# A change to a kernel

A Trainium2 kernel in raw Bass. Each change is traced through the code before it is run; then its result is given, and at the end why.

## The inputs

The reference program's inputs, by name, type and shape:

~~~text
x: float32 [64, 64, 1024]
itok_B_78_3631: int32 [64]
L0_cond_log_dt: float32 [64]
L0_cond_C: float32 [64, 64, 2]
L0_cond_log_A_real: float32 [64, 64]
L0_cond_A_imag: float32 [64, 64]
L0_cond_D: float32 [64]
L0_ffn_w_gate: float32 [2752, 1024]
L0_ffn_w_up: float32 [2752, 1024]
L0_ffn_w_down: float32 [1024, 2752]
~~~

## The kernel

This version passes the check below. Parts that the changes do not touch are left out, as marked.

~~~python
import math
from contextlib import ExitStack
import concourse.bass as bass
from concourse import mybir
ALU = mybir.AluOpType
ACT = mybir.ActivationFunctionType
F32 = mybir.dt.float32
F32R = mybir.dt.float32r
BF16 = mybir.dt.bfloat16
I32 = mybir.dt.int32
X = mybir.AxisListType.X
P = 128
QMAX = 127.0
S_MIN = 1e-8
ROUND = 1.5 * 2.0**23
TURN_RAD = 6.283185
def split_dims(x_shape, gate_shape):
    B, H, L = x_shape
    F = gate_shape[0]
    return dict(
        B=B, H=H, L=L, F=F,
        C=L // P,
        TILES=B * H // P,
        FC=-(-F // P),
        KROW=L + P,
    )
def unit_slot(d, par, u):
    start = par * (2 * d["F"] - 2 * d["L"]) + u * d["L"]
    return slice(start, start + d["L"])
def reduce_turns(dve, tick, phase, angle, turns, bound):
# ... lines 31 to 34 left out
    tick(dve.tensor_scalar(turns, angle, 1.0 / (2 * math.pi), ROUND, ALU.mult, ALU.add))
    tick(dve.tensor_scalar(turns, turns, ROUND, None, ALU.subtract))
# ... lines 37 to 43 left out
def load_rows(sp, x, x_bufs, x_loaded, i, par, B):
    for hh in range(2):
        sp.dma_start(x_bufs[par][hh * B:(hh + 1) * B, :],
                     x[:, bass.ds(2 * i + hh, 1), :].squeeze(1)).then_inc(x_loaded[par], 16)
def long_filters(nc, ctx, d, banks, log_dt, C, log_A_real, A_imag, D, lengths, k_rev, ident, ones, identb, rounder, mask, scratch,
                 x, w_gate, w_up, w_f32, toep, x_bufs, t_loaded, x_loaded, w_loaded):
    H, B, L, NC = d["H"], d["B"], d["L"], d["C"]
    N = log_A_real.shape[1]
    H2 = H // 2
    R = 32
# ... lines 54 to 64 left out
    def sem(name):
        return ctx.enter_context(nc.semaphore(name))
# ... lines 67 to 81 left out
    last_one = sb([1, R])
# ... lines 83 to 89 left out
    ps_cols = banks[7][:, 0:4 * H2].rearrange("p (k h) -> p k h", k=4)
    HB = 512 // R
    ps_k = [banks[b][0:R, :].rearrange("p (a r) -> p a r", a=HB) for b in (6, 5, 4, 3)]
# ... lines 93 to 109 left out
    halves = [slice(0, HB), slice(HB, 2 * HB)]
    assert H2 == 2 * HB
    powers = power[:].unsqueeze(2).to_broadcast([P, 2, H2, R])
    def over(k):
        return cols[:, k, :].unsqueeze(2).to_broadcast([P, H2, R])
# ... lines 115 to 120 left out
    def on_sync(sp):
# ... lines 122 to 126 left out
        sp.dma_start(len_i[:], lengths.rearrange("(a b) -> a b", a=1).to_broadcast([P, B])).then_inc(len_loaded, 16)
        for i in range(2):
            load_rows(sp, x, x_bufs, x_loaded, i, i, B)
        for i in range(2):
            for g, w in enumerate((w_gate, w_up)):
                sp.dma_start(w_f32[:, unit_slot(d, i, g)], w[i * P:(i + 1) * P, :]).then_inc(w_loaded[2 * i + g], 16)
        sp.wait_ge(consts_ready, 1)
        sp.dma_start(k_rev[:, L:L + P], zeros[:]).then_inc(k_stored, 16)
        for b in range(len(ps_k)):
# ... lines 136 to 141 left out
            first = b // 2 * HB
            heads = k_rev[2 * first + b % 2:2 * (first + HB):2, 0:L]
            sp.dma_start(heads.rearrange("a (q r) -> q a r", r=R),
                         k_sb[:, b % 2, first:first + HB]).then_inc(k_stored, 16)
        sp.wait_ge(k_stored, 16 + 16 * len(ps_k))
    def on_vector(dve):
# ... lines 148 to 153 left out
        tick(dve.tensor_scalar(e_n[:], logs[:], 1.0 / ln2, ROUND, ALU.mult, ALU.add))
        tick(dve.tensor_scalar(e_n[:], e_n[:], ROUND, None, ALU.subtract))
# ... lines 156 to 168 left out
        for hp in range(2):
            half = slice(hp * N, hp * N + N)
# ... lines 171 to 181 left out
        tick(dve.tensor_tensor(mask[:], len_f[:].unsqueeze(1).to_broadcast([P, NC, B]),
                               place_f[:].unsqueeze(2).to_broadcast([P, NC, B]), ALU.is_gt))
# ... lines 184 to 213 left out
        for half, hs in enumerate(halves):
            for kind in range(2):
                tick(dve.tensor_tensor(phase[:, kind, hs], over(1)[:, hs], powers[:, kind, hs], ALU.mult))
            tick(dve.tensor_scalar(turns[:, :, hs], phase[:, :, hs], ROUND, ROUND, ALU.add, ALU.subtract))
            tick(dve.tensor_tensor(phase[:, :, hs], phase[:, :, hs], turns[:, :, hs], ALU.subtract))
            reached["phase", half] = count[0]
        for half, hs in enumerate(halves):
# ... lines 221 to 223 left out
            tick(dve.scalar_tensor_tensor(out=co, in0=co, scalar=0.5, in1=de, op0=ALU.subtract, op1=ALU.mult))
# ... lines 225 to 230 left out
            tick(dve.tensor_tensor(high_re[:, hs], t1, t0, ALU.subtract))
# ... lines 232 to 235 left out
    def on_gpsimd(pool):
        pool.memset(ident[:], 0.0).then_inc(const_step, 1)
        pool.memset(last_one[:], 0.0).then_inc(const_step, 1)
# ... lines 239 to 241 left out
        pool.memset(rounder[:], ROUND)
# ... lines 243 to 246 left out
        pool.affine_select(out=ident[:], in_=ident[:], compare_op=ALU.not_equal, fill=1.0, base=0,
                           pattern=[[-1, P]], channel_multiplier=1).then_inc(const_step, 1)
        pool.affine_select(out=last_one[:], in_=last_one[:], compare_op=ALU.not_equal, fill=1.0,
                           base=-(R - 1), pattern=[[1, R]], channel_multiplier=0).then_inc(const_step, 1)
        pool.wait_ge(const_step, 3)
        pool.tensor_copy(identb[:], ident[:]).then_inc(consts_ready, 1)
# ... lines 253 to 262 left out
        pool.tensor_tensor(s(W_IM), s(W_IM), s(C1), ALU.subtract).then_inc(pool_small, 1)
    def on_scalar(act):
# ... lines 265 to 271 left out
        for half, hs in enumerate(halves):
# ... lines 273 to 278 left out
    def copy_filters(act, half):
        for b in (2 * half, 2 * half + 1):
            act.wait_ge(dve_step, reached["tables", half])
            act.wait_ge(k_done, b + 1)
            first = b // 2 * HB
            act.activation(k_sb[:, b % 2, first:first + HB, :], ps_k[b][:], ACT.Copy).then_inc(k_copied, 1)
    def on_tensor(pe):
        pe.wait_ge(consts_ready, 1)
        pe.wait_ge(dve_step, reached["small"])
        for k, src in enumerate((A, FRAC, CT_RE, CT_IM)):
            last = pe.transpose(ps_cols[:, k, :], s(src), ident[0:H2, 0:H2])
        last.then_inc(cols_done, 1)
        for b in range(len(ps_k)):
            hp, first = b % 2, b // 2 * HB
            pe.matmul(ps_k[b][:], last_one[:], d_rows[0:1, hp, first:first + HB, :], start=True, stop=False,
                      skip_group_check=True).then_inc(d_added, 1)
        make_filters(pe, 0)
    def make_filters(pe, half):
        first = half * HB
        pe.wait_ge(dve_step, reached["tables", half])
        pe.wait_ge(d_added, 2 * half + 2)
        last = [None, None]
        for j in range(HB):
            for hp in range(2):
                rows = slice(N * hp, N * hp + N)
                pe.matmul(ps_k[2 * half + hp][:, j, :], high_re[rows, first + j, :], cosine[rows, 1, first + j, :],
                          start=False, stop=False, skip_group_check=True)
            for hp in range(2):
                rows = slice(N * hp, N * hp + N)
                last[hp] = pe.matmul(ps_k[2 * half + hp][:, j, :], high_im[rows, first + j, :],
                                     sine[rows, 1, first + j, :], start=False, stop=True, skip_group_check=True)
        for hp in range(2):
            last[hp].then_inc(k_done, 1)
    return dict(sync=on_sync, vector=on_vector, gpsimd=on_gpsimd, scalar=on_scalar, tensor=on_tensor,
                copy_filters=copy_filters, make_filters=make_filters, k_copied=k_copied, k_stored=k_stored)
def convolve_and_pack(nc, ctx, d, banks, filters, x, w_gate, w_up, w_down, k_rev, xq_dram, s_dram, ident, ones, identb, rounder, mask,
                      wgu, wd, sx_all, w_f32, toep, u, tail, x_bufs, t_loaded, x_loaded, w_loaded):
    B, H, L, F, NC, TILES, FC, KROW = (d[k] for k in ("B", "H", "L", "F", "C", "TILES", "FC", "KROW"))
    GU_ITERS = FC
    DOWN_TILES = L // P
    DOWN_FIRST = GU_ITERS + 1
    WEIGHT_ITERS = DOWN_FIRST + DOWN_TILES
    GU_UNITS = 2 * GU_ITERS
    BATCHES = -(-FC // NC)
    assert WEIGHT_ITERS <= TILES and BATCHES == 3 and F % 64 == 0 and FC % 2 == 0
    def sb(name, shape, dt=F32):
        return ctx.enter_context(nc.sbuf_tensor(name, shape, dt))
    def sem(name):
        return ctx.enter_context(nc.semaphore(name))
    w_int = sb("w_int", [P, FC * P], BF16)
    w_inv = sb("w_inv", [P, 2, 2])
    w_max = sb("w_max", [P, 2])
    w_s = sb("w_s", [P, 2])
    s_cols = sb("s_cols", [P, GU_UNITS + DOWN_TILES])
    s_rows = sb("s_rows", [GU_UNITS + DOWN_TILES, P])
    y = tail[:, 0:2 * L].rearrange("p (k c h b) -> p k c h b", k=2, c=NC, h=2)
    xq = tail[:, 2 * L:2 * L + L // 2].bitcast(BF16).rearrange("p (c t) -> p c t", c=NC)
    y_max, diag = tail[:, 5 * L // 2:5 * L // 2 + P], tail[:, 5 * L // 2 + P:5 * L // 2 + 2 * P]
    t_max = sb("t_max", [P, 1])
    t_s = sb("t_s", [P, 1])
    t_inv = sb("t_inv", [P, 1])
    ps_x = banks[0:2]
# ... lines 341 to 346 stand in the diff
    u_done = sem("u_done")
    conv_done = sem("conv_done")
    y_masked = sem("y_masked")
    y_max_done = sem("y_max_done")
    max_turned = sem("max_turned")
    scale_step = sem("scale_step")
    diag_ready = sem("diag_ready")
    inv_spread = sem("inv_spread")
# ... lines 355 to 361 stand in the diff
    w_int_ready = sem("w_int_ready")
    w_turned = sem("w_turned")
    w_placed = sem("w_placed")
    s_turned = sem("s_turned")
    s_copied = sem("s_copied")
    s_stored = sem("s_stored")
    def row_of(i):
        return min(P * i, F - P) if isinstance(i, int) else P * i
    stage = ["gu"]
    def gate_stage(i):
        return i < GU_ITERS if isinstance(i, int) else stage[0] == "gu"
    def has(i, end):
        return not isinstance(i, int) or i < end
# ... lines 375 to 378 left out
    def down_half(par):
        return slice(down_slot(par) * F, (down_slot(par) + 1) * F)
    def down_stage(i):
        return DOWN_FIRST <= i < WEIGHT_ITERS if isinstance(i, int) else stage[0] == "down"
    def weight_turn(i):
        return i if gate_stage(i) else i - (DOWN_FIRST - GU_ITERS)
    def down_cols(k):
        return slice(k * L, min(F, (k + 1) * L))
    def turn_cols(k):
        return slice(k * L, min(FC * P, (k + 1) * L))
    def pieces(i, k):
        return 2 * i + k if gate_stage(i) else BATCHES * i + (GU_UNITS - BATCHES * DOWN_FIRST) + k
    def run(eng, body, between=lambda: None):
        body(0, 0)
        body(1, 1)
        stage[0] = "gu"
        with eng.Fori(2, GU_ITERS - 5, 2) as i:
            body(i, 0)
            body(i + 1, 1)
        for i in range(GU_ITERS - 4, DOWN_FIRST):
            body(i, i % 2)
        between()
        stage[0] = "down"
        with eng.Fori(DOWN_FIRST, WEIGHT_ITERS - 3, 2) as i:
            body(i, DOWN_FIRST % 2)
            body(i + 1, 1 - DOWN_FIRST % 2)
        for i in range(WEIGHT_ITERS - 2, TILES):
            body(i, i % 2)
    def on_sync(sp):
        def load_t(i, par, hh):
            load_toeplitz(sp, k_rev, toep, t_loaded, i, par, hh, L, KROW)
        def load_x(i, par):
            load_rows(sp, x, x_bufs, x_loaded, i, par, B)
        def load_gu(i, par, u):
            sp.dma_start(w_f32[:, slot(par, u)], (w_gate, w_up)[u][bass.ds(row_of(i), P), :]).then_inc(
                w_loaded[2 * par + u], 16)
        def load_down(i, par):
            sp.dma_start(w_f32[:, down_half(par)],
                         w_down[bass.ds((i - DOWN_FIRST) * P, P), :]).then_inc(down_loaded[down_slot(par)], 16)
        def body(i, par):
            if gate_stage(i):
# ... lines 420 to 433 stand in the diff
            if isinstance(i, int) and GU_ITERS - 2 <= i < GU_ITERS:
# ... lines 435 to 451 stand in the diff
            if has(i, TILES - 2):
                sp.wait_ge(conv_done, 2 * i + 2)
                load_t(i + 2, par, 1)
            if isinstance(i, int) and i == TILES - 1:
                store_xq(i)
        def store_xq(i):
            sp.wait_ge(xq_ready, i + 1)
            sp.dma_start(xq_dram[bass.ds(i, 1), :, :].squeeze(0), xq[:].rearrange("p c t -> p (c t)")).then_inc(xq_stored, 16)
        def store_scales(part):
            sp.wait_ge(s_copied, part + 1)
            full = FC - 1
            if part == 0:
                for g in range(2):
                    sp.dma_start(s_dram[g, 0:full * P].rearrange("(t p) -> t p", p=P),
                                 s_rows[g * FC:g * FC + full, :]).then_inc(s_stored, 16)
                    sp.dma_start(s_dram[g, full * P:F].rearrange("(a p) -> a p", a=1),
                                 s_rows[g * FC + full:(g + 1) * FC, P - (F - full * P):P]).then_inc(s_stored, 16)
                sp.wait_ge(s_stored, 64)
            else:
                sp.dma_start(s_dram[2, 0:L].rearrange("(t p) -> t p", p=P),
                             s_rows[0:DOWN_TILES, :]).then_inc(s_stored, 16)
# ... lines 473 to 479 stand in the diff
                pool.wait_ge(w_rounded, 2 * i + k + 1)
                src, out = w_f32[:, slot(par, k)][:, ::-1], w_int[:, k * L:(k + 1) * L]
            else:
                pool.wait_ge(w_rounded, i + GU_UNITS - DOWN_FIRST + 1)
                cols = down_cols(k)
                src, out = w_f32[:, down_half(par)][:, cols], w_int[:, cols]
            if turned is not None:
                pool.wait_ge(w_turned, turned)
            if not gate_stage(i) and k == BATCHES - 1:
                pool.tensor_tensor(w_int[:, F:FC * P], w_f32[:, down_half(par)][:, F - (FC * P - F):F],
                                   rounder[:].to_broadcast([P, FC * P - F]), ALU.subtract)
            pool.tensor_tensor(out, src, rounder[:].to_broadcast([P, out.shape[1]]),
                               ALU.subtract).then_inc(w_int_ready, 1)
        unround(0, 0, 0, None)
        def body(i, par):
            if gate_stage(i):
                unround(i, par, 1, pieces(i, 1) - 1 if not isinstance(i, int) or i >= 1 else None)
            elif down_stage(i):
                unround(i, par, 2, pieces(i, 0))
            if not gate_stage(i) and has(i, WEIGHT_ITERS - 1):
                unround(i + 1, 1 - par, 0, pieces(i, 0) + 1 if down_stage(i) else GU_UNITS)
            if gate_stage(i) and has(i, GU_ITERS - 1):
                unround(i + 1, 1 - par, 0, pieces(i, 0) + 1)
            if not gate_stage(i) and has(i, WEIGHT_ITERS - 1):
                unround(i + 1, 1 - par, 1, pieces(i, 1) + 1 if down_stage(i) else GU_UNITS)
        run(pool, body)
    def on_scalar(act):
        def take_u(i, par, k):
            half = slice(k * NC // 2, (k + 1) * NC // 2)
            act.wait_ge(x_turned, 2 * i + k + 1)
            if not isinstance(i, int) or i >= 2:
                act.wait_ge(conv_done, 2 * i - 2)
            act.activation(u[:, par, :, half, :], ps_x[k][:].rearrange("p (c h b) -> p h c b", h=2, b=B),
                           ACT.Copy).then_inc(u_done, 1)
        def round_gu(i, par, u):
            act.wait_ge(w_inv_ready, i + 1)
            cols = slot(par, u)
            act.activation(w_f32[:, cols], w_f32[:, cols], ACT.Copy, scale=w_inv[:, par, u:u + 1],
                           bias=ROUND).then_inc(w_rounded, 1)
        def round_down(i, par):
            act.wait_ge(w_inv_ready, weight_turn(i) + 1)
            cols = down_half(par)
            act.activation(w_f32[:, cols], w_f32[:, cols], ACT.Copy, scale=w_inv[:, par, 0:1],
                           bias=ROUND).then_inc(w_rounded, 1)
        def place_w(i, par, k):
            if isinstance(i, int) and i == 0 and k == 0:
                act.wait_ge(k_stored, 80)
            act.wait_ge(w_turned, pieces(i, k) + 1)
            if gate_stage(i):
                dst = wgu[:, :, bass.ds(row_of(i) + k * F, P)]
                act.activation(dst, ps_w[k][:], ACT.Copy).then_inc(w_placed, 1)
                return
            bank = ps_w[(BATCHES * down_slot(par) + k) % 2]
            cols = bass.ds((i - DOWN_FIRST) * P, P)
            whole = min(NC, FC - NC * k)
            act.activation(wd[:, NC * k:NC * k + whole, cols], bank[:, 0:whole, :], ACT.Copy).then_inc(w_placed, 1)
# ... lines 536 to 540 left out
        def body(i, par):
            if gate_stage(i):
                if not isinstance(i, int) or i >= 1:
                    place_w(i - 1, 1 - par, 1)
            elif isinstance(i, int) and i == GU_ITERS:
                place_w(i - 1, 1 - par, 1)
            if has(i, TILES - 1):
                take_u(i + 1, 1 - par, 0)
                take_u(i + 1, 1 - par, 1)
            if gate_stage(i):
                if has(i, GU_ITERS - 1):
                    round_gu(i + 1, 1 - par, 0)
            elif down_stage(i):
                place_w(i, par, 0)
                place_w(i, par, 1)
            if not gate_stage(i) and has(i, WEIGHT_ITERS - 1):
                round_down(i + 1, 1 - par)
            if gate_stage(i):
                place_w(i, par, 0)
            if gate_stage(i):
                if has(i, GU_ITERS - 1):
                    round_gu(i + 1, 1 - par, 1)
            elif down_stage(i):
# ... lines 564 to 574 stand in the diff
            dve.wait_ge(w_loaded[2 * par], 8 * i - 8 * par + 16)
            dve.tensor_reduce(w_max[:, 0:1], w_f32[:, slot(par, 0)], X, ALU.max, apply_absolute_value=True)
        def scale_w(i, par):
            n = 2 if gate_stage(i) else 1
            if gate_stage(i):
                dve.wait_ge(w_loaded[2 * par + 1], 8 * i - 8 * par + 16)
                ins = dve.tensor_reduce(w_max[:, 1:2], w_f32[:, slot(par, 1)], X, ALU.max,
                                        apply_absolute_value=True)
            else:
                q = down_slot(par)
                dve.wait_ge(down_loaded[q], 8 * (i - DOWN_FIRST) - 8 * q + 16)
                ins = dve.tensor_reduce(w_max[:, 0:1], w_f32[:, down_half(par)], X, ALU.max,
# ... lines 587 to 592 left out
            if not isinstance(i, int) or i >= 2:
                if gate_stage(i):
                    rounded = 2 * i - 2
                else:
                    rounded = GU_UNITS if isinstance(i, int) and i < DOWN_FIRST + 2 else i + GU_UNITS - DOWN_FIRST - 1
                dve.wait_ge(w_rounded, rounded)
            dve.reciprocal(w_inv[:, par, 0:n], w_s[:, 0:n]).then_inc(w_inv_ready, 1)
            if gate_stage(i):
                kept = s_cols[:, 0:GU_UNITS].rearrange("p (u t) -> p t u", u=2)[:, bass.ds(i, 1), :].squeeze(1)
            else:
                kept = s_cols[:, bass.ds(i + GU_UNITS - DOWN_FIRST, 1)]
            dve.tensor_copy(kept, w_s[:, 0:n]).then_inc(w_step, 1)
            dve.wait_ge(w_step, 3 * turn + 3)
        def mask_y(i, par, hh):
            if hh == 0 and (not isinstance(i, int) or i >= 2):
                dve.wait_ge(xq_ready, i - 1)
            dve.wait_ge(conv_done, 2 * i + hh + 1)
            dve.tensor_tensor(y[:, par, :, hh, :], ps_y[hh][:], mask[:], ALU.mult).then_inc(y_masked, 1)
        def scale_y(i):
            dve.wait_ge(max_turned, i + 1)
            dve.tensor_reduce(t_max[:], ps_m[:], X, ALU.max).then_inc(scale_step, 1)
# ... lines 614 to 619 left out
            dve.tensor_scalar(diag[:], ident[:], t_inv[:], None, ALU.mult).then_inc(diag_ready, 1)
        def max_y(i, par):
            dve.wait_ge(y_masked, 2 * i + 2)
            dve.tensor_reduce(y_max[:], y[:, par].rearrange("p c h b -> p (h b) c"), X, ALU.max,
                              apply_absolute_value=True).then_inc(y_max_done, 1)
        def quantise_y(i, par):
            dve.wait_ge(inv_spread, i + 1)
            v = y[:, par].rearrange("p c h b -> p c (h b)")
            dve.tensor_tensor(v, v, ps_i[:].unsqueeze(1).to_broadcast([P, NC, P]), ALU.mult).then_inc(y_scaled, 1)
            dve.wait_ge(y_scaled, i + 1)
            if not isinstance(i, int) or i >= 1:
                dve.wait_ge(xq_stored, 16 * i)
            dve.tensor_scalar(xq[:], v, ROUND, ROUND, ALU.add, ALU.subtract).then_inc(xq_ready, 1)
# ... lines 633 to 635 left out
        def body(i, par):
            mask_y(i, par, 0)
            if not isinstance(i, int) or i >= 1:
                scale_y(i - 1)
            if gate_stage(i) and has(i, GU_ITERS - 1):
                scale_w(i + 1, 1 - par)
            mask_y(i, par, 1)
            last_one = isinstance(i, int) and i == TILES - 1
            if last_one:
                max_y(i, par)
            if not isinstance(i, int) or i >= 1:
                quantise_y(i - 1, 1 - par)
            if not last_one:
                max_y(i, par)
            if gate_stage(i) and has(i, GU_ITERS - 2):
                first_max(i + 2, par)
            elif not isinstance(i, int) or DOWN_FIRST - 2 <= i < WEIGHT_ITERS - 2:
                scale_w(i + 2, par)
        run(dve, body)
        return lambda: scale_y(TILES - 1), lambda: quantise_y(TILES - 1, (TILES - 1) % 2)
    def on_tensor(pe):
        def await_x(i, par):
            pe.wait_ge(x_loaded[par], 16 * i - 16 * par + 32)
        def turn_x(par, k):
            for c in range(NC // 2):
                first = (k * NC // 2 + c) * P
                last = pe.transpose(ps_x[k][:, c * P:(c + 1) * P], x_bufs[par][:, first:first + P], ident[:])
            last.then_inc(x_turned, 1)
        def convolve(i, par, hh):
# ... lines 665 to 667 left out
            if not isinstance(i, int) or i >= 1:
                pe.wait_ge(y_masked, 2 * i + hh - 1)
            out = ps_y[hh][:].rearrange("p c b -> p (c b)")
            ahead = u[:, par, hh].rearrange("p c b -> p (c b)")
            for dist in range(NC):
                block_cols = slice((NC - 1 - dist) * P, (NC - dist) * P)
                n = (NC - dist) * B
                last = pe.matmul(out[:, dist * B:NC * B], toep[:, slot, block_cols], ahead[:, 0:n],
                                 start=(dist == 0), stop=(dist == NC - 1), skip_group_check=True)
            last.then_inc(conv_done, 1)
        def turn_w(i, par, k):
            m = pieces(i, k)
            pe.wait_ge(w_int_ready, m + 1)
            if not isinstance(i, int) or m >= 2:
                pe.wait_ge(w_placed, m - 1)
            if gate_stage(i):
                bank, start, stop = ps_w[k], k * L, (k + 1) * L
            else:
                cols = turn_cols(k)
                bank, start, stop = ps_w[(BATCHES * down_slot(par) + k) % 2], cols.start, cols.stop
            for c, f in enumerate(range(start, stop, P)):
                last = pe.transpose(bank[:, c, :], w_int[:, f:f + P], identb[:])
            last.then_inc(w_turned, 1)
        def turn_max(i):
            pe.wait_ge(y_max_done, i + 1)
            pe.transpose(ps_m[:], y_max[:], ident[:]).then_inc(max_turned, 1)
        def spread_inv(i):
            pe.wait_ge(diag_ready, i + 1)
            pe.matmul(ps_i[:], ones[:], diag[:], start=True, stop=True).then_inc(inv_spread, 1)
# ... lines 697 to 703 stand in the diff
        filters["make_filters"](pe, 1)
        def body(i, par):
            last_one = isinstance(i, int) and i == TILES - 1
            for hh in range(2):
                convolve(i, par, hh)
                if isinstance(i, int) and i == 0 and hh == 0:
                    pe.wait_ge(k_copied, 4)
                if not last_one and hh == 0:
                    await_x(i + 1, 1 - par)
                    for k in range(2):
                        turn_x(1 - par, k)
                if gate_stage(i) or down_stage(i):
                    turn_w(i, par, hh if gate_stage(i) else 2 * hh)
                    if hh == 0 and not gate_stage(i):
                        turn_w(i, par, 1)
                if not isinstance(i, int) or i >= 1:
                    if hh == 0:
                        turn_max(i - 1)
                    else:
                        spread_inv(i - 1)
# ... lines 724 to 735 stand in the diff
def feed_forward(nc, ctx, d, banks, pack, chunk, tail, edge, x, out, xq_dram, s_dram, identb, rounder, wgu, wd, sx_all,
                 s_gate_up, rows):
    B, H, L, F, NC, TILES, FC = (d[k] for k in ("B", "H", "L", "F", "C", "TILES", "FC"))
    W = 512
    PAIRS = -(-F // W)
    HALVES = L // W
# ... lines 742 to 750 stand in the diff
        return ctx.enter_context(nc.semaphore(name))
    s_gate, s_up = s_gate_up[:, 0:F], s_gate_up[:, F:2 * F]
    h = chunk[:, 0:2 * F].rearrange("p (k f) -> p k f", k=2)
    s_down = (sb("s_down", [P, W]), edge)
    h_int = pack["w_int"]
    h_t = tail[:, 0:FC * P // 2].bitcast(BF16).rearrange("p (c r) -> p c r", c=FC)
    res = tail[:, FC * P // 2:FC * P // 2 + L]
    spare = [chunk[:, 2 * F + k * W:2 * F + (k + 1) * W] for k in range(3)]
    g_buf = spare[0:2]
    u_buf = (spare[2], sb("u_more", [P, W]))
    xq = tile_slots(rows, NC)
    h_max = sb("h_max", [P, 2, PAIRS])
    h_top = sb("h_top", [P, 1])
    h_s = sb("h_s", [P, 2])
    h_inv = sb("h_inv", [P, 2])
# ... lines 766 to 772 stand in the diff
    out_stored = sem("out_stored")
    gu_done = sem("gu_done")
    gu_scaled = sem("gu_scaled")
    silu_done = sem("silu_done")
    h_ready = sem("h_ready")
    h_maxed = sem("h_maxed")
    h_scale = sem("h_scale")
# ... lines 780 to 788 stand in the diff
    def run(eng, body):
        body(0, 0)
        body(1, 1)
        with eng.Fori(2, TILES - 3, 2) as t:
            body(t, 0)
            body(t + 1, 1)
        for t in range(TILES - 2, TILES):
            body(t, t % 2)
    def later(t, n):
        return not isinstance(t, int) or t >= n
    def on_sync(sp):
        def load_xq(t, par):
            sp.dma_start(xq[:, par].rearrange("p c t -> p (c t)"), xq_dram[t, :, :]).then_inc(xq_loaded[par], 16)
        def load_res(t):
            for hh in range(2):
                sp.dma_start(res[hh * B:(hh + 1) * B, :], x[:, 2 * t + hh, :]).then_inc(res_loaded, 16)
        def store(t):
            sp.wait_ge(out_ready, HALVES * t + HALVES)
            for hh in range(2):
                sp.dma_start(out[:, 2 * t + hh, :], res[hh * B:(hh + 1) * B, :]).then_inc(out_stored, 16)
        def turn_h(t, j):
            c0, n = j * (W // P), min(W // P, FC - j * (W // P))
# ... lines 811 to 817 stand in the diff
        def body(t, par):
            if later(t, 1):
                for j in range(PAIRS):
                    turn_h(t - 1, j)
            if later(t, 2):
                store(t - 2)
                sp.wait_ge(out_stored, 32 * t - 32)
                load_res(t - 1)
            if not isinstance(t, int) or t + 2 < TILES:
                sp.wait_ge(gu_done, 2 * PAIRS * t + 2 * PAIRS)
# ... lines 828 to 833 stand in the diff
            if t + 1 < TILES:
                load_res(t + 1)
    def on_tensor(pe, turn_last_max, spread_last_inv):
        def gate_up(t, par, j):
            cols = piece(j)
            n = cols.stop - cols.start
            for k, (bank, first) in enumerate(((ps_g[j % 2], 0), (ps_u[j % 2], F))):
                if later(t, 1) or j >= 2:
                    pe.wait_ge(gu_scaled, 2 * PAIRS * t + 2 * j + k - 3)
                for c in range(NC):
                    last = pe.matmul(bank[:, 0:n], xq[:, par, c, :],
# ... lines 845 to 885 stand in the diff
                if not later(t, 1) and j == 0:
                    turn_last_max()
                if not later(t, 1) and j == 1:
                    spread_last_inv()
# ... lines 890 to 897 stand in the diff
            cols = piece(j)
            n = cols.stop - cols.start
            sx = sx_all[:, bass.ds(t, 1)]
            for k, (bank, buf, s) in enumerate(((ps_g[j % 2], g_buf, s_gate), (ps_u[j % 2], u_buf, s_up))):
                dve.wait_ge(gu_done, 2 * PAIRS * t + 2 * j + k + 1)
                dve.scalar_tensor_tensor(out=buf[j % 2][:, 0:n], in0=bank[:, 0:n], scalar=sx, in1=s[:, cols],
                                         op0=ALU.mult, op1=ALU.mult).then_inc(gu_scaled, 1)
        def product(t, par, j):
            cols = piece(j)
            n = cols.stop - cols.start
            m = PAIRS * t + j
            dve.wait_ge(silu_done, m + 1)
# ... lines 910 to 914 left out
        def scale_h(t, par):
            dve.wait_ge(h_maxed, PAIRS * t + PAIRS)
            dve.tensor_reduce(h_top[:], h_max[:, par, :], X, ALU.max).then_inc(h_scale, 1)
            dve.wait_ge(h_scale, 2 * t + 1)
            dve.tensor_scalar(h_s[:, par:par + 1], h_top[:], 1.0 / QMAX, S_MIN, ALU.mult, ALU.max).then_inc(h_scale, 1)
            dve.wait_ge(h_scale, 2 * t + 2)
            dve.reciprocal(h_inv[:, par:par + 1], h_s[:, par:par + 1]).then_inc(h_inv_ready, 1)
        def finish(t, par):
            dve.wait_ge(res_loaded, 32 * t + 32)
            for o in range(HALVES):
                cols = slice(o * W, (o + 1) * W)
                dve.wait_ge(down_done, HALVES * t + o + 1)
                dve.scalar_tensor_tensor(out=ps_o[o][:], in0=ps_o[o][:], scalar=h_s[:, par:par + 1], in1=s_down[o][:],
                                         op0=ALU.mult, op1=ALU.mult).then_inc(down_scaled, 1)
                dve.wait_ge(down_scaled, HALVES * t + o + 1)
# ... lines 930 to 936 stand in the diff
                    scale_last_y()
                if j >= 1:
                    product(t, par, j - 1)
                if not later(t, 1) and j == 1:
                    quantise_last_y()
                if j == 1 and later(t, 2):
                    finish(t - 2, par)
            product(t, par, PAIRS - 1)
            scale_h(t, par)
            if isinstance(t, int) and t == 1:
                dve.wait_ge(s_down_loaded, 32)
        run(dve, body)
        for j in range(PAIRS):
# ... lines 950 to 955 stand in the diff
    def on_scalar(act):
        def silu(t, j):
            n = piece(j).stop - piece(j).start
            act.wait_ge(gu_scaled, 2 * PAIRS * t + 2 * j + 1)
            act.activation(g_buf[j % 2][:, 0:n], g_buf[j % 2][:, 0:n], ACT.Silu).then_inc(silu_done, 1)
        def round_h(t, par, j):
            cols = piece(j)
            if j == 0:
# ... lines 964 to 979 stand in the diff
                    round_h(t - 1, 1 - par, 2 * j)
                    round_h(t - 1, 1 - par, 2 * j + 1)
                silu(t, j)
# ... lines 983 to 990 stand in the diff
            pool.wait_ge(h_rounded, m + 1)
            if later(t, 1):
                pool.wait_ge(h_moved, 16 * PAIRS * t)
            n = piece(j).stop - piece(j).start
            if j == PAIRS - 1:
                pool.tensor_tensor(h_int[:, F:FC * P], h[:, par, F - (FC * P - F):F],
                                   rounder[:].to_broadcast([P, FC * P - F]), ALU.subtract)
            pool.tensor_tensor(h_int[:, piece(j)], h[:, par, piece(j)], rounder[:].to_broadcast([P, n]),
                               ALU.subtract).then_inc(h_int_ready, 1)
        def body(t, par):
            if isinstance(t, int) and t == TILES - 1:
                return
            for j in range(PAIRS):
                unround(t, par, j)
        run(pool, body)
    return dict(sync=on_sync, vector=on_vector, gpsimd=on_gpsimd, scalar=on_scalar, tensor=on_tensor)
def build(nc, x, lengths, log_dt, C, log_A_real, A_imag, D, w_gate, w_up, w_down, out):
    d = split_dims(x.shape, w_gate.shape)
    k_rev = nc.dram_tensor("k_rev", [d["H"], d["KROW"]], F32).ap()
    xq_dram = nc.dram_tensor("xq_dram", [d["TILES"], P, d["L"]], BF16).ap()
    s_dram = nc.dram_tensor("s_dram", [3, d["F"]], F32).ap()
    with ExitStack() as ctx:
        def sb(name, shape, dt=F32):
            return ctx.enter_context(nc.sbuf_tensor(name, shape, dt))
        wgu = sb("wgu", [P, d["C"], 2 * d["F"]], BF16)
        wd = sb("wd", [P, d["FC"], d["L"]], BF16)
        sx_all = sb("sx_all", [P, d["TILES"]])
        identb = sb("identb", [P, P], BF16)
        rounder = sb("rounder", [P, 1])
        wide = sb("wide", [P, 2 * d["F"]])
        rows = sb("rows", [P, d["L"]])
        edge = sb("edge", [P, 512])
        ident, ones = edge[:, 0:P], edge[:, P:2 * P]
        mask = edge[:, 2 * P:4 * P].bitcast(BF16).rearrange("p (c b) -> p c b", c=d["C"])
# ... lines 1025 to 1027 left out
        x_bufs = (rows, chunk[:, 4 * d["L"]:5 * d["L"]])
        u = chunk[:, 5 * d["L"]:7 * d["L"]].rearrange("p (k h c b) -> p k h c b", k=2, h=2, c=d["C"])
        scratch = wgu[:].rearrange("p c f -> p (c f)").bitcast(F32)
        banks = [ctx.enter_context(nc.psum_tensor(f"bank{j}", [P, 512], F32)) for j in range(8)]
# ... lines 1032 to 1034 left out
        filters = long_filters(nc, ctx, d, banks, log_dt, C, log_A_real, A_imag, D, lengths, k_rev, ident, ones, identb,
                               rounder, mask, scratch, x, w_gate, w_up, wide, toep, x_bufs, t_loaded, x_loaded, w_loaded)
        pack = convolve_and_pack(nc, ctx, d, banks, filters, x, w_gate, w_up, w_down, k_rev, xq_dram, s_dram, ident, ones,
                                 identb, rounder, mask, wgu, wd, sx_all, wide, toep, u, tail, x_bufs, t_loaded, x_loaded,
                                 w_loaded)
        ffn = feed_forward(nc, ctx, d, banks, pack, chunk, tail, edge, x, out, xq_dram, s_dram, identb, rounder, wgu, wd, sx_all,
                           wide, rows)
        block = ctx.enter_context(nc.Block())
        @block.sync
        def _(sp):
            filters["sync"](sp)
            pack["sync"](sp)
            ffn["sync"](sp)
        @block.vector
        def _(dve):
            filters["vector"](dve)
            scale_last_y, quantise_last_y = pack["vector"](dve)
            ffn["vector"](dve, scale_last_y, quantise_last_y)
        @block.gpsimd
        def _(pool):
            filters["gpsimd"](pool)
            pack["gpsimd"](pool)
            ffn["gpsimd"](pool)
        @block.scalar
        def _(act):
            filters["scalar"](act)
            pack["scalar"](act)
            ffn["scalar"](act)
        @block.tensor
        def _(pe):
            filters["tensor"](pe)
            turn_last_max, spread_last_inv = pack["tensor"](pe)
# ... lines 1067 to 1084 left out
~~~

## The check

Each version is built for the chip and then run in the instruction-level simulator with its race detector on. The run must end, and the outputs must be finite and agree with the reference within bounds. A version can fail by a data race, a semaphore race, a deadlock, NaN or inf, wrong values, a read of memory that it has not written, or a refusal by the build. The simulator fills memory that was never written with NaN and refuses most reads of bytes that still belong to an earlier tile. The race detector takes semaphore waits and drains, with what follows from them, as order. Queue order serves between TensorE's matmuls and transposes, except in the row-tile case below; on another engine it does not order a compute instruction's write after an earlier compute instruction's read, whatever the distance. It also counts as data races, when nothing orders them, two engines on one PSUM bank and 32-partition quadrant, reads included; two matmuls from different row tiles of one tiling mode into one bank and quadrant; and two Pool instructions in which different Q7 cores both read or both write the same 16 partitions, the cores being counted from each operand's start partition. A wait on an engine's compute instruction covers its earlier compute instructions. Most reads of SBUF or PSUM bytes last written under another tensor's name are refused, padding included.

## Change 1, to the kernel above

~~~diff
--- before.py
+++ after.py
@@ -341,6 +341,7 @@
     ps_y = [b[:].rearrange("p (c b) -> p c b", c=NC) for b in banks[2:4]]
     ps_w = [b[:].bitcast(BF16).rearrange("p (c t) -> p c t", c=NC) for b in banks[4:6]]
     ps_m, ps_i = (b[:, 0:P] for b in banks[6:8])
+    ps_s = banks[6][:, P:2 * P]
     k_copied, k_stored = filters["k_copied"], filters["k_stored"]
     down_loaded = [sem(f"down_loaded{j}") for j in range(2)]
     x_turned = sem("x_turned")
@@ -355,7 +356,8 @@
     y_scaled = sem("y_scaled")
     xq_ready = sem("xq_ready")
     xq_stored = sem("xq_stored")
-    ahead_loaded = sem("ahead_loaded")
+    rows_loaded = sem("rows_loaded")
+    scales_loaded = sem("scales_loaded")
     w_step = sem("w_step")
     w_inv_ready = sem("w_inv_ready")
     w_rounded = sem("w_rounded")
@@ -420,14 +422,14 @@
                 if has(i, GU_ITERS - 2):
                     sp.wait_ge(w_int_ready, pieces(i, 0) + 1)
                     load_gu(i + 2, par, 0)
-            elif down_stage(i) and has(i, WEIGHT_ITERS - 2):
-                sp.wait_ge(w_int_ready, pieces(i, BATCHES))
-                load_down(i + 2, par)
             if has(i, TILES - 2):
                 sp.wait_ge(x_turned, 2 * i + 2)
                 load_x(i + 2, par)
                 sp.wait_ge(conv_done, 2 * i + 1)
                 load_t(i + 2, par, 0)
+            if down_stage(i) and has(i, WEIGHT_ITERS - 2):
+                sp.wait_ge(w_int_ready, pieces(i, BATCHES))
+                load_down(i + 2, par)
             if gate_stage(i) and has(i, GU_ITERS - 2):
                 sp.wait_ge(w_int_ready, pieces(i, 1) + 1)
                 load_gu(i + 2, par, 1)
@@ -435,17 +437,18 @@
                 first = DOWN_FIRST + i - (GU_ITERS - 2)
                 sp.wait_ge(w_int_ready, pieces(i, 1) + 1)
                 load_down(first, first % 2)
-            if isinstance(i, int) and i == TILES - 1:
-                sp.wait_ge(w_int_ready, pieces(WEIGHT_ITERS - 1, BATCHES - 1) + 1)
-                for g in range(2):
-                    sp.dma_start(w_f32[:, g * F:(g + 1) * F],
-                                 s_dram[g:g + 1, 0:F].to_broadcast([P, F])).then_inc(ahead_loaded, 16)
-                sp.wait_ge(x_turned, 2 * TILES)
+            if isinstance(i, int) and i == TILES - 2:
+                sp.wait_ge(x_turned, 2 * i + 2)
                 sp.wait_ge(xq_stored, 32)
                 slots = tile_slots(x_bufs[0], NC)
                 for k in range(2):
                     sp.dma_start(slots[:, k].rearrange("p c t -> p (c t)"),
-                                 xq_dram[k:k + 1, :, :].squeeze(0)).then_inc(ahead_loaded, 16)
+                                 xq_dram[k:k + 1, :, :].squeeze(0)).then_inc(rows_loaded, 16)
+                sp.wait_ge(w_int_ready, pieces(WEIGHT_ITERS - 1, BATCHES - 1) + 1)
+                for g in range(2):
+                    sp.dma_start(w_f32[:, g * F:(g + 1) * F],
+                                 s_dram[g:g + 1, 0:F].to_broadcast([P, F])).then_inc(scales_loaded, 16)
+            if isinstance(i, int) and i == TILES - 1:
                 store_scales(1)
             if not isinstance(i, int) or i >= 1:
                 store_xq(i - 1)
@@ -473,7 +476,8 @@
                 sp.wait_ge(s_stored, 80)
         run(sp, body, lambda: store_scales(0))
         sp.wait_ge(xq_stored, 16 * TILES)
-        sp.wait_ge(ahead_loaded, 64)
+        sp.wait_ge(rows_loaded, 32)
+        sp.wait_ge(scales_loaded, 32)
     def on_gpsimd(pool):
         def unround(i, par, k, turned):
             if gate_stage(i):
@@ -564,11 +568,11 @@
                 place_w(i, par, 2)
             if isinstance(i, int) and i == GU_ITERS:
                 act.wait_ge(s_turned, 1)
-                act.activation(s_rows[0:GU_UNITS, :], ps_m[0:GU_UNITS, :], ACT.Copy).then_inc(s_copied, 1)
+                act.activation(s_rows[0:GU_UNITS, :], ps_s[0:GU_UNITS, :], ACT.Copy).then_inc(s_copied, 1)
             if isinstance(i, int) and i == WEIGHT_ITERS - 1:
                 act.wait_ge(s_stored, 64)
                 act.wait_ge(s_turned, 2)
-                act.activation(s_rows[0:DOWN_TILES, :], ps_m[0:DOWN_TILES, :], ACT.Copy).then_inc(s_copied, 1)
+                act.activation(s_rows[0:DOWN_TILES, :], ps_s[0:DOWN_TILES, :], ACT.Copy).then_inc(s_copied, 1)
         run(act, body)
     def on_vector(dve):
         def first_max(i, par):
@@ -697,7 +701,7 @@
         def turn_scales(first, n, at, steps):
             pe.wait_ge(diag_ready, at)
             pe.wait_ge(w_step, steps)
-            pe.transpose(ps_m[0:n, :], s_cols[:, first:first + n], ident[:]).then_inc(s_turned, 1)
+            pe.transpose(ps_s[0:n, :], s_cols[:, first:first + n], ident[:]).then_inc(s_turned, 1)
         await_x(0, 0)
         for k in range(2):
             turn_x(0, k)
@@ -724,12 +728,12 @@
             if isinstance(i, int) and i == GU_ITERS:
                 turn_scales(0, GU_UNITS, i, 3 * GU_ITERS)
             if isinstance(i, int) and i == WEIGHT_ITERS - 1:
+                pe.wait_ge(s_copied, 1)
                 turn_scales(GU_UNITS, DOWN_TILES, i, 3 * (GU_ITERS + DOWN_TILES))
-                pe.wait_ge(s_copied, 2)
-        run(pe, body, lambda: pe.wait_ge(s_copied, 1))
+        run(pe, body)
         return lambda: turn_max(TILES - 1), lambda: spread_inv(TILES - 1)
     return dict(sync=on_sync, vector=on_vector, gpsimd=on_gpsimd, scalar=on_scalar, tensor=on_tensor,
-                w_int=w_int, conv_done=conv_done, y_masked=y_masked, w_placed=w_placed, ahead_loaded=ahead_loaded,
+                w_int=w_int, conv_done=conv_done, y_masked=y_masked, w_placed=w_placed, rows_loaded=rows_loaded, scales_loaded=scales_loaded,
                 w_pieces=GU_UNITS + BATCHES * DOWN_TILES)
 def tile_slots(rows, chunks):
     return rows[:].bitcast(BF16).rearrange("p (s c t) -> p s c t", s=2, c=chunks)
@@ -742,9 +746,6 @@
     assert PAIRS == 6 and HALVES == 2 and TILES % 2 == 0
     def piece(j):
         return slice(j * W, min(F, (j + 1) * W))
-    def chunks(j):
-        lo, hi = j * W, min(F, (j + 1) * W)
-        return [(f // P, f, min(P, hi - f)) for f in range(lo, hi, P)]
     def sb(name, shape, dt=F32):
         return ctx.enter_context(nc.sbuf_tensor(name, shape, dt))
     def sem(name):
@@ -766,7 +767,6 @@
     ps_g = [banks[0], banks[4]]
     ps_u = [banks[1], banks[5]]
     ps_o = banks[2:4]
-    ps_t = [b[:].bitcast(BF16)[:, 0:W].rearrange("p (c r) -> p c r", r=P) for b in banks[6:8]]
     s_down_loaded = sem("s_down_loaded")
     xq_loaded = [sem(f"xq_loaded{j}") for j in range(2)]
     res_loaded = sem("res_loaded")
@@ -780,9 +780,8 @@
     h_inv_ready = sem("h_inv_ready")
     h_rounded = sem("h_rounded")
     h_int_ready = sem("h_int_ready")
-    h_turned = sem("h_turned")
     h_moved = sem("h_moved")
-    h_placed = sem("h_placed")
+    last_moved = [sem(f"last_moved{j}") for j in range(PAIRS)]
     down_done = sem("down_done")
     down_scaled = sem("down_scaled")
     out_ready = sem("out_ready")
@@ -811,7 +810,8 @@
             sp.wait_ge(h_int_ready, PAIRS * t + j + 1)
             if j == 0 and later(t, 1):
                 sp.wait_ge(down_done, HALVES * t)
-            sp.dma_start_transpose(h_t[:, c0:c0 + n, :], h_int[:, c0 * P:(c0 + n) * P]).then_inc(h_moved, 16)
+            moved = last_moved[j] if isinstance(t, int) and t == TILES - 1 else h_moved
+            sp.dma_start_transpose(h_t[:, c0:c0 + n, :], h_int[:, c0 * P:(c0 + n) * P]).then_inc(moved, 16)
         for o in range(HALVES):
             sp.dma_start(s_down[o][:], s_dram[2:3, o * W:(o + 1) * W].to_broadcast([P, W])).then_inc(s_down_loaded, 16)
         load_res(0)
@@ -828,6 +828,8 @@
                 load_xq(t + 2, par)
         for t in range(TILES):
             body(t, t % 2)
+        for j in range(PAIRS):
+            turn_h(TILES - 1, j)
         for t in (TILES - 2, TILES - 1):
             store(t)
             sp.wait_ge(out_stored, 32 * t + 32)
@@ -845,41 +847,29 @@
                                      wgu[:, NC - 1 - c, first + cols.start:first + cols.stop],
                                      start=(c == 0), stop=(c == NC - 1))
                 last.then_inc(gu_done, 1)
-        def turn_h(t, j):
-            pe.wait_ge(h_int_ready, PAIRS * t + j + 1)
-            if j >= 2:
-                pe.wait_ge(h_placed, j - 1)
-            for k, (c, f, width) in enumerate(chunks(j)):
-                last = pe.transpose(ps_t[j % 2][0:width, k, :], h_int[:, f:f + width], identb[:])
-            last.then_inc(h_turned, 1)
         def down(t):
-            last_one = isinstance(t, int) and t == TILES - 1
             if not later(t, 1):
                 pe.wait_ge(pack["y_masked"], 2 * TILES)
+            last_one = isinstance(t, int) and t == TILES - 1
             if not last_one:
                 pe.wait_ge(h_moved, 16 * PAIRS * t + 16 * PAIRS)
             edge = F - (FC - 1) * P
             for o in range(HALVES):
                 if later(t, 1):
                     pe.wait_ge(out_ready, HALVES * t - HALVES + o + 1)
-                for c in range(FC if last_one else FC - 1):
+                for c in range(FC - 1):
                     if last_one and o == 0 and c % (W // P) == 0:
-                        pe.wait_ge(h_placed, c // (W // P) + 1)
-                    width = min(P, F - c * P)
-                    last = pe.matmul(ps_o[o][:], h_t[0:width, c, :], wd[0:width, c, o * W:(o + 1) * W],
-                                     start=(c == 0), stop=(c == FC - 1))
-                if last_one:
-                    last.then_inc(down_done, 1)
-            if not last_one:
-                for o in range(HALVES):
-                    rows = slice(o * edge, (o + 1) * edge)
-                    pe.matmul(ps_o[o][:], h_t[rows, FC - 1, :], wd[rows, FC - 1, o * W:(o + 1) * W],
-                              start=False, stop=True).then_inc(down_done, 1)
+                        pe.wait_ge(last_moved[c // (W // P)], 16)
+                    pe.matmul(ps_o[o][:], h_t[:, c, :], wd[:, c, o * W:(o + 1) * W], start=(c == 0), stop=False)
+            for o in range(HALVES):
+                rows = slice(o * edge, (o + 1) * edge)
+                pe.matmul(ps_o[o][:], h_t[rows, FC - 1, :], wd[rows, FC - 1, o * W:(o + 1) * W],
+                          start=False, stop=True).then_inc(down_done, 1)
         def body(t, par):
             if later(t, 2):
                 pe.wait_ge(xq_loaded[par], 8 * t - 8 * par)
             if not later(t, 1):
-                pe.wait_ge(pack["ahead_loaded"], 64)
+                pe.wait_ge(pack["rows_loaded"], 32)
                 pe.wait_ge(pack["w_placed"], pack["w_pieces"])
             for j in range(PAIRS):
                 gate_up(t, par, j)
@@ -890,8 +880,6 @@
             if later(t, 1):
                 down(t - 1)
         run(pe, body)
-        for j in range(PAIRS):
-            turn_h(TILES - 1, j)
         down(TILES - 1)
     def on_vector(dve, scale_last_y, quantise_last_y):
         def scale(t, j):
@@ -930,7 +918,7 @@
                 dve.tensor_tensor(res[:, cols], ps_o[o][:], res[:, cols], ALU.add).then_inc(out_ready, 1)
         def body(t, par):
             if not later(t, 1):
-                dve.wait_ge(pack["ahead_loaded"], 64)
+                dve.wait_ge(pack["scales_loaded"], 32)
             for j in range(PAIRS):
                 scale(t, j)
                 if not later(t, 1) and j == 0:
@@ -950,6 +938,8 @@
             m = PAIRS * (TILES - 1) + j
             dve.wait_ge(h_rounded, m + 1)
             dve.wait_ge(h_moved, 16 * PAIRS * (TILES - 1))
+            if j == PAIRS - 1:
+                dve.tensor_scalar(h_int[:, F:FC * P], h[:, 1, F - (FC * P - F):F], ROUND, None, ALU.subtract)
             dve.tensor_scalar(h_int[:, piece(j)], h[:, 1, piece(j)], ROUND, None, ALU.subtract).then_inc(h_int_ready, 1)
         finish(TILES - 2, 0)
         finish(TILES - 1, 1)
@@ -964,16 +954,6 @@
                 act.wait_ge(h_inv_ready, t + 1)
             act.activation(h[:, par, cols], h[:, par, cols], ACT.Copy, scale=h_inv[:, par:par + 1],
                            bias=ROUND).then_inc(h_rounded, 1)
-        def place_h(t, j):
-            act.wait_ge(h_turned, j + 1)
-            if j == 0:
-                act.wait_ge(down_done, HALVES * t)
-            whole = [c for c in chunks(j) if c[2] == P]
-            c0 = whole[0][0]
-            last = act.activation(h_t[:, c0:c0 + len(whole), :], ps_t[j % 2][:, 0:len(whole), :], ACT.Copy)
-            for c, _, width in chunks(j)[len(whole):]:
-                last = act.activation(h_t[0:width, c, :], ps_t[j % 2][0:width, len(whole), :], ACT.Copy)
-            last.then_inc(h_placed, 1)
         def body(t, par):
             for j in range(PAIRS):
                 if later(t, 1) and j < 3:
@@ -983,8 +963,6 @@
         run(act, body)
         for j in range(PAIRS):
             round_h(TILES - 1, 1, j)
-        for j in range(PAIRS):
-            place_h(TILES - 1, j)
     def on_gpsimd(pool):
         def unround(t, par, j):
             m = PAIRS * t + j
~~~

### Trace

**Step 1. The hunks.**
- H1: new view `ps_s = banks[6][:, P:2 * P]`, beside `ps_m` in bank 6.
- H2: `ahead_loaded` is split into `rows_loaded` and `scales_loaded`.
- H3: `load_down(i + 2)` moves after `load_x` and `load_t`.
- H4: the slot loads into `x_bufs[0]` and the scale broadcasts into `w_f32` move to i = TILES-2; the `x_turned` wait becomes `2 * i + 2`.
- H5: final SP waits, 32 on each new semaphore.
- H6, H7: ScalarE reads and `turn_scales` writes use `ps_s`.
- H8: `pe.wait_ge(s_copied, 2)` and the `between` wait on `s_copied` 1 go; `s_copied` 1 is awaited before the second `turn_scales`.
- H9, H10, H11: `chunks`, `ps_t`, `h_turned`, `h_placed` go; `last_moved[0..5]` is added.
- H12, H13: SP transposes the last tile by DMA, incrementing `last_moved[j]`.
- H14: PE `turn_h` goes; `down` takes one form for all tiles; the `rows_loaded` wait.
- H15: PE's last `turn_h` loop goes.
- H16: VectorE waits on `scales_loaded`.
- H17: VectorE writes `h_int[:, F:FC * P]` at j = 5.
- H18, H19: `place_h` and its loop go.

**Step 2. Sizes.** `ps_y` views 512 columns as `c b`, and a tile holds 2·B = 128 rows, so B = 64, NC = 8, L = 1024. PAIRS = 6, `F % 64 == 0` and FC even admit FC = 22 or 24. `rows = slice(o * edge, (o + 1) * edge)` over two halves needs edge ≤ 64, so F = 2752 with FC = 22, or F = 3008 with FC = 24. `unit_slot` and the `Fori` bounds fit both; the steps below use FC = 22. Then GU_ITERS = 22, DOWN_FIRST = 23, WEIGHT_ITERS = 31, GU_UNITS = 44, DOWN_TILES = 8. The ScalarE wait and `store_scales(1)` put WEIGHT_ITERS-1 and TILES-1 close together; `H2 == 2 * HB` gives H2 = 32, H = 64, TILES = 32. The assert `WEIGHT_ITERS <= TILES` then excludes FC = 24 (33 > 32), which confirms FC = 22.

**Step 3. H1, H6, H7: where `ps_s` lies.** `ps_m` is bank 6, columns 0:128, all partitions. `ps_s` is bank 6, columns 128:256; the first use covers partitions 0:44 (quadrants 0 and 1), the second 0:8 (quadrant 0). The check counts two engines on one bank and quadrant as a race. The Trainium skill, "PSUM — Partial Sum Buffer", states that a different address in the same bank and quadrant still collides. The move to new columns separates nothing.

**Step 4. H8, the first scale turn, i = 22.**
- PE body 22: `turn_max(21)`, `spread_inv(21)`, then `turn_scales(0, 44, 22, 66)` after `diag_ready` ≥ 22. That wait follows `scale_y(21)`'s read of `ps_m`, so the transpose is ordered after VectorE's read.
- ScalarE, end of body 22: `act.wait_ge(s_turned, 1)`, then it reads `ps_s[0:44, :]` and increments `s_copied` to 1.
- PE body 23, hh = 0: `turn_max(22)` runs `pe.transpose(ps_m[:], y_max[:], ident[:])` into bank 6, all four quadrants.

The static range is `range(18, 23)`, so `between()` sat exactly between bodies 22 and 23, and it held `pe.wait_ge(s_copied, 1)`. It is now removed. Does another wait order `turn_max(22)` after the ScalarE read?

**Step 5. PE's waits in body 23 before `turn_max(22)`.**
- `convolve(23, 1, 0)`: lines 665 to 667 are left out. The `u` it needs comes from `take_u(23, ...)`, issued in ScalarE body 22 before the copy. A wait for `take_u(24)` cannot be met there, since `turn_x` for tile 24 follows this convolve on PE. `y_masked` ≥ 45 is `mask_y(22, ·, 0)`, which depends on `conv_done` 45 and `xq_ready` 21.
- `await_x(24, 0)`: a DMA that SP issued in body 22, before `store_scales(0)` and its `s_copied` wait.
- `turn_w(23, 1, 0)`: m = 3·23 + (44 − 69) = 44. It waits `w_int_ready` ≥ 45 and `w_placed` ≥ 43. Piece 44 is unrounded after `w_rounded` ≥ 45, which is `round_down(23)` in ScalarE body 22, before the copy.
- `turn_w(23, 1, 1)`: m = 45, `w_placed` ≥ 44. The 44th placement is `place_w(21, ·, 1)` at the head of ScalarE body 22. `w_int_ready` ≥ 46 needs the same `w_rounded` 45 and `w_turned` 44.
- `turn_max(22)`: `y_max_done` ≥ 23, from VectorE `max_y(22)`. VectorE body 22 waits on `conv_done` 46, `max_turned` 22, `inv_spread` 22 and `xq_stored` 336. The last is `store_xq(20)` in SP body 21. None involves the copy.

The first ScalarE instructions after the copy are `take_u(24)` and `place_w(23, ·, 0)`, the 45th placement. PE first waits for 45 in `turn_w(23, 1, 2)`, m = 46, at hh = 1, which comes after `turn_max(22)`. So nothing printed orders the ScalarE read of bank 6, quadrants 0 and 1, with the TensorE write of bank 6. VectorE's `scale_y(22)` read of `ps_m`, gated only by `max_turned` 23, is unordered with the copy too.

**Step 6. H8, the second turn, i = 30.** The new `s_copied` ≥ 1 wait protects `ps_s` from overwrite. The removed `s_copied` 2 wait stood before body 31. In body 31 neither stage holds, so PE runs `convolve(31, 1, 0)` and then `turn_max(30)`. The `u` comes from `take_u(31)`, before the copy at the end of ScalarE body 30. The same conflict recurs on quadrant 0.

**Step 7. H3, H4, H5.** `load_down` keeps its own wait and only moves later on SP. At i = 30, `x_turned` ≥ 62 covers both turns of tile 30, the last reader of `x_bufs[0]`; tile 31 uses `x_bufs[1]`. The wait `w_int_ready` ≥ pieces(30, 2) + 1 = 68 is the last piece. GpSimd issues it in body 30 after `w_turned` 65, which PE reaches without SP body 30. `s_dram[0:2]` was stored under `s_stored` ≥ 64 in `between`. Each new semaphore takes two DMAs and is awaited at the full 32, so no partial count passes.

**Step 8. H14, H16.** PE reads only the slots and waits on `rows_loaded`; VectorE reads `s_gate`, `s_up` and waits on `scales_loaded`. Each reader keeps the load it needs.

**Step 9. H12 to H15, H17 to H19.** SP `turn_h(31, j)` waits `h_int_ready` ≥ 187 + j. At j = 0 it also waits `down_done` ≥ 62, the wait that left with `place_h`. VectorE raises `h_int_ready` before `finish(30)`, so `store(30)` behind it forms no cycle. In `down(31)`, c = 0, 4, …, 20 waits on `last_moved[0..5]`; j = 5 moves chunks 20 and 21, so the edge matmuls are covered. They go to banks 2 and 3, one per row tile. The H17 write reads `h[:, 1, 2688:2752]` after `h_rounded` and `h_moved` ≥ 16·6·31. The increment on the next VectorE instruction covers it under the check's rule.

**Step 10. Weighing.** The feed-forward and load changes close on printed waits. The removal of both `s_copied` waits leaves ScalarE reading bank 6 while TensorE writes `ps_m` in the same bank and quadrants. The lack of order holds on every schedule and is met first at tiles 22 and 23, ahead of the repeat at tile 30. The forecast is a data race, a PSUM bank conflict.

Verdict before the run: it fails with a data race (chance of passing: 5 in 100).

### Result

The version failed with a data race.

~~~text
PsumBankConflict: PSUM bank conflict (core 0): PE WRITE(bank6) and the earlier Activation READ(bank6) both use PSUM bank 6, partitions 0-31, and nothing orders them: the earlier instruction is Activation instruction #152 and engine PE is only synchronized with Activation instructions through #151.
Prior Instruction I-3017 : ACT Activation wait:S[s_turned]>=1 out=[dt.float32@s_rows_set:[[128, 44], [1, 128]]] in=[dt.float32@bank6_set+128:[[512, 44], [1, 128]], 0, 1, 0] func=ActivationFunctionType.Copy  update:S[s_copied]++1
Current Instruction I-4048 :  PE Matmult wait:S[y_max_done]>=R[PE_PE_run_fori_3976_i_snap_3979] out=[dt.float32@bank6_set:[[512, 128], [1, 128]]] in=[dt.float32@edge_set:[[512, 128], [1, 128]], dt.float32@tail_set+2560:[[2816, 128], [1, 128]]] start_tensor_calc=True stop_tensor_calc=True is_transpose=True tile_size=(128, 128) tile_position=(0, 0)  update:S[max_turned]++1
~~~

## Trying a fix

Steps 4 to 6 found this. ACT #152, waiting `s_turned` 1, is the first copy out of `ps_s`; PE I-4048 is loop-indexed `turn_max`, from 22, writing bank6. Restore `between`, since body 23 is inside `Fori`, and mend its repeat after i = 30.

~~~diff
--- before.py
+++ after.py
@@ -731,5 +731,6 @@
                 pe.wait_ge(s_copied, 1)
                 turn_scales(GU_UNITS, DOWN_TILES, i, 3 * (GU_ITERS + DOWN_TILES))
-        run(pe, body)
+                pe.wait_ge(s_copied, 2)
+        run(pe, body, lambda: pe.wait_ge(s_copied, 1))
         return lambda: turn_max(TILES - 1), lambda: spread_inv(TILES - 1)
     return dict(sync=on_sync, vector=on_vector, gpsimd=on_gpsimd, scalar=on_scalar, tensor=on_tensor,
~~~

Each ScalarE copy now ends before PE can issue the next `turn_max`, and VectorE's `scale_y` follows that through `max_turned`. Both copies depend only on earlier PE work and on `s_stored` 64 from SP's `between`, so no cycle is seen. The counts reach exactly 1 and 2. The remaining risk is a second fault, hidden so far, in the moved loads or in the last tile's DMA transposes; the printed waits there appear complete. Chance of passing: 89 in 100.

The patched version passed the check.

The run shows that both bank conflicts are gone and that the check finds no deadlock or further fault; it was not run on a chip. The patch cures the fault with more order than needed: `convolve`, `turn_x` and `turn_w` of body 23 also wait for the first copy, and `convolve` of body 31 for the second, so that overlap is given up. Waits just before `turn_max(i - 1)` would do. The added `pe.wait_ge(s_copied, 1)` before the second `turn_scales` is now redundant. The forecast's "depend only on earlier PE work" is false: `round_down`, earlier in ScalarE's queue, waits on VectorE's `w_inv_ready`.

## Why change 1 failed

The deciding rule comes from the check: two engines on one bank and 32-partition quadrant race unless ordered. The Trainium skill, "PSUM — Partial Sum Buffer", agrees for different columns. Before the change, `run(pe, body, lambda: pe.wait_ge(s_copied, 1))` and `pe.wait_ge(s_copied, 2)` protected the copies.

A chip would be harmed whenever the two accesses overlap in time: by that page it raises `PSUM_COLLISION`, and a colliding read can return wrong scales (not run).

The trace in hindsight. Steps 3 to 6 decided it and hold. Step 5 rested on the left-out waits of `convolve`; "through #151" settles that they do not reach the copy. The second conflict, in step 6, was not reached by the failing run. The patched version closes it with `pe.wait_ge(s_copied, 2)` at the end of PE body 30. The unordered `scale_y(22)` read is closed by the restored wait for `s_copied` 1 in `between`, through `max_turned`. Steps 7 to 9 agree with the simulator pass, which keeps those changes.

To carry over. When a change moves a PSUM view to other columns of the same bank and drops a wait, find each other engine's next access to that bank and quadrant and check that a wait still orders it after the read.
